# A change to a kernel

A Trainium2 kernel in raw Bass. Each change is traced through the code before it is run; then its result is given, and at the end why.

## The inputs

The reference program's inputs, by name, type and shape:

~~~text
x: float32 [8, 256, 512]
cond_2048: float32 [8, 512]
L0_cond_W_emb: float32 [512, 1024]
L0_cond_b_emb: float32 [1024]
L0_cond_g_norm: float32 [512]
L0_cond_W_qkv: float32 [512, 1536]
L0_cond_g_q: float32 [32]
L0_cond_g_k: float32 [32]
L0_cond_W_out: float32 [512, 512]
L1_cond_Wq: float32 [16, 256, 16]
L1_cond_Wk: float32 [16, 256, 16]
L1_cond_Wv: float32 [16, 256, 16]
L1_cond_Wo: float32 [256, 256]
~~~

## The kernel

This version passes the check below. Parts that the changes do not touch are left out, as marked.

~~~python
import concourse.bass as bass
from concourse import mybir
from contextlib import ExitStack
B, N, D, H, HD = 8, 256, 512, 16, 32
P = 128
NT = N // P
KC = D // P
G = 4
NG = H // G
NP = H // 2
S1, DK = 512, 16
ET, QT = N // P, S1 // P
SHIFT_ROW = 3 * HD
# ... lines 14 to 22 left out
MAX_T_SLOTS = {6: 1, 14: 0}
# ... lines 24 to 40 left out
def wait(eng, sem, value):
    if not isinstance(value, int) or value > 0:
        eng.wait_ge(sem, value)
def maxima_of(slot, k, batch, slots):
    heads = slots.get(slot, ())[k:k + 1] if batch is not None else ()
    return [h for h in heads if h is not None]
def settle(eng, count, batch):
    if not isinstance(batch, int):
        eng.sem_inc(count, 1)
def f32(ap):
    return ap.bitcast(F32)
def build(nc, x, cond, W_emb, b_emb, g_norm, W_qkv, g_q, g_k, W_out, L1_Wq, L1_Wk, L1_Wv, L1_Wo, out):
    ctx = ExitStack()
    with ctx:
        def sb(name, shape, dt=F32, where=ctx):
            return where.enter_context(nc.sbuf_tensor(name, shape, dt))
        def sem(name):
            return ctx.enter_context(nc.semaphore(name))
        wqkv_hi = sb("wqkv_hi", [P, KC, 3 * D], F32R)
        wqkv_lo = sb("wqkv_lo", [P, KC, 3 * D], F32R)
        wout_hi = sb("wout_hi", [P, KC, D], F32R)
        wout_lo = sb("wout_lo", [P, KC, D], F32R)
        ident_r = sb("ident_r", [P, P], F32R)
        ident = ident_r[:].bitcast(F32)
        gain_bc = sb("gain_bc", [P, HD])
        eps_col = sb("eps_col", [P, 1])
        cond_T = sb("cond_T", [P, B, KC])
        biasgain_T = sb("biasgain_T", [P, 12])
        mod_all = sb("mod_all", [P, B, 2 * KC])
        mod_cur = sb("mod_cur", [P, 2 * KC])
        wq1 = sb("wq1", [P, ET, 112])
# ... lines 72 to 86 stand in the diff
        k_stack = sb("k_stack", [SHIFT_ROW + 1, H, N], F32R)
        qk_raw = sb("qk_raw", [P, NT, 2, D])
        o_hi = sb("o_hi", [P, NG, N], F32R)
        o_lo = sb("o_lo", [P, NG, N], F32R)
        v_raw = sb("v_raw", [P, NT, D])
        e = [sb(f"e{k}", [P, NT, N]) for k in range(2)]
        head_ms = sb("head_ms", [P, 4, H])
        head_y = sb("head_y", [P, 4, H])
        head_t = sb("head_t", [P, H])
        x_in = sb("x_in", [P, NT, D])
        x_ms = sb("x_ms", [P, NT])
        x_y = sb("x_y", [P, NT])
        x_t = sb("x_t", [P, NT])
        xn_T = sb("xn_T", [P, KC, N])
        squares = [xn_T[:, 2 * k:2 * k + 2].rearrange("p c n -> p (c n)") for k in range(2)]
        xn_hi = sb("xn_hi", [P, KC, N], F32R)
        xn_lo = sb("xn_lo", [P, KC, N], F32R)
        v_pad = sb("v_pad", [P, NT, NP, PAIR])
        maxima = sb("maxima", [P, 2, NT, H // 2])
# ... lines 106 to 111 stand in the diff
        q1 = sb("q1", [96, S1], F32R)[:]
        k1 = sb("k1", [96, S1], F32R)[:]
        head1_T = sb("head1_T", [2 * DK, S1])[:]
        kv1 = sb("kv1", [112, S1])
        sums1 = kv1[0:4 * DK]
        v1 = sb("v1", [P, QT, P], F32R)
        e1 = [sb(f"e1_{k}", [P, S1]) for k in range(2)]
        min1 = sb("min1", [P, QT])
        e1_hi = sb("e1_hi", [P, QT, P], F32R)
        e1_lo = sb("e1_lo", [P, QT, P], F32R)
        def bank(name):
            return ctx.enter_context(nc.psum_tensor(name, [P, 512], F32))
        ps_logit = [bank(f"ps_logit{k}") for k in range(2)]
# ... lines 125 to 139 stand in the diff
            sem, ["p_proj1", "p_vT", "p_score1", "p_eT", "p_o1", "p_out1"])
        a_xms, a_xln, a_xy, a_xnT, a_raw, a_sq, a_ln, a_y, a_v, a_hi, a_stack, a_e, a_ohi = map(
            sem, ["a_xms", "a_xln", "a_xy", "a_xnT", "a_raw", "a_sq", "a_ln", "a_y", "a_v", "a_hi",
                  "a_stack", "a_e", "a_ohi"])
        a_oln, a_oy = map(sem, ["a_oln", "a_oy"])
        a_q1, a_vT, a_v1, a_e1, a_e1hi, a_sums = map(sem, ["a_q1", "a_vT", "a_v1", "a_e1", "a_e1hi", "a_sums"])
        v_ms, v_nt, v_y, v_qkn, v_stack, v_max, v_shift, v_oy, v_o, v_x1 = map(
            sem, ["v_ms", "v_nt", "v_y", "v_qkn", "v_stack", "v_max", "v_shift", "v_oy", "v_o",
                  "v_x1"])
        v_q1, v_k1, v_v1, v_score1, v_e1lo, v_head1, v_x2 = map(
            sem, ["v_q1", "v_k1", "v_v1", "v_score1", "v_e1lo", "v_head1", "v_x2"])
        g_mod, g_xhi, g_xlo, g_kgain, g_split, g_olo = map(
            sem, ["g_mod", "g_xhi", "g_xlo", "g_kgain", "g_split", "g_olo"])
        g_vpad, g_xn, g_x = map(sem, ["g_vpad", "g_xn", "g_x"])
        g_pad0, g_pad, g_k1hi, g_k1lo = map(sem, ["g_pad0", "g_pad", "g_k1hi", "g_k1lo"])
        passed_pool, passed_sp, passed_dve, passed_pe = map(
            sem, ["passed_pool", "passed_sp", "passed_dve", "passed_pe"])
        block = ctx.enter_context(nc.Block())
        def steps(eng, step):
# ... lines 159 to 162 left out
            with eng.Fori(2, B - 2) as i:
                step(i - 2, i - 1, i, i + 1, i + 2)
            step(B - 4, B - 3, B - 2, B - 1, None)
            step(B - 3, B - 2, B - 1, None, None)
            step(B - 2, B - 1, None, None, None)
            step(B - 1, None, None, None, None)
        @block.sync
        def _(sp):
            sp.dma_start(cond_in[:], cond).then_inc(s_cond, 16)
            sp.dma_start(rows_in[0:8, :], b_emb.rearrange("(c p) -> c p", p=P)).then_inc(s_rows, 16)
            sp.dma_start(rows_in[8:12, :], g_norm.rearrange("(c p) -> c p", p=P)).then_inc(s_rows, 16)
            w_emb_v = W_emb.rearrange("(c p) n -> p c n", p=P)
            def load_x(n):
                if not isinstance(n, int) or n > 0:
                    sp.wait_ge(p_xT, at(n, 2, 0))
                settle(sp, passed_sp, n)
# ... lines 179 to 185 stand in the diff
                sp.dma_start(gq_bc[:], g_q.partition_broadcast(P)).then_inc(s_gains, 16)
                sp.dma_start(gk_bc[:], g_k.partition_broadcast(P)).then_inc(s_gains, 16)
                sp.dma_start(w_out_in[:], W_out.rearrange("(c p) n -> p c n", p=P)).then_inc(s_wout, 16)
                for k in range(2):
                    sp.dma_start(wo1_in[k * DK:(k + 1) * DK],
                                 L1_Wo.rearrange("(j i) n -> i j n", i=DK)).then_inc(s_wo1, 16)
                for k, w in enumerate((L1_Wq, L1_Wk, L1_Wv)):
                    sp.dma_start(w1_in[:, k], w[1].rearrange("(e p) d -> p e d", p=P)).then_inc(s_w1, 16)
            def shift_rows(half, batch):
                wait(sp, v_shift, at(batch, 2, half + 1))
                settle(sp, passed_sp, batch)
                h0 = half * (H // 2)
                wait(sp, p_logit, at(batch, H, -(H // 2)) if half == 0 else at(batch, H, 0))
                settle(sp, passed_sp, batch)
                for t in range(NT):
                    sp.dma_start(
                        f32(q_stack[SHIFT_ROW:SHIFT_ROW + 1, h0:h0 + H // 2, t * P:(t + 1) * P]),
                        f32(shift_T[half][t * (H // 2):(t + 1) * (H // 2), :]),
                    ).then_inc(s_shift[half], 16)
            def step(r, l, b, f, n):
                if n is not None:
# ... lines 207 to 212 stand in the diff
                    wait(sp, v_k1, at(l, 1, 0))
                    settle(sp, passed_sp, l)
                    wait(sp, g_pad, at(l, 1, 0))
                    settle(sp, passed_sp, l)
                    sp.dma_start(mask_bc[:], cond[l].partition_broadcast(P)).then_inc(s_mask, 16)
                if r is not None:
                    sp.wait_ge(v_x2, at(r, 2, 2))
                    settle(sp, passed_sp, r)
                    sp.dma_start(out[r].rearrange("(t p) d -> p t d", p=P), x1[:]).then_inc(s_out, 16)
                if l is not None:
                    wait(sp, s_out, at(l, 16, 0))
                    settle(sp, passed_sp, l)
                    sp.dma_start(x1[:], x[l].rearrange("(t p) d -> p t d", p=P)).then_inc(s_resid, 16)
# ... lines 226 to 229 left out
            steps(sp, step)
            sp.wait_ge(s_out, 16 * B)
        @block.gpsimd
        def _(pool):
# ... lines 234 to 238 left out
            g.memset(v_pad[:], 0.0).then_inc(s_const, 1)
            pool.wait_ge(s_const, 5)
            g.affine_select(out=ident_r[:], in_=ident_zero, compare_op=ALU.not_equal, fill=1.0, base=0,
                            pattern=[[-1, P]], channel_multiplier=1).then_inc(s_ident, 1)
            for k in (2, 6):
                g.memset(v_pad[:, :, :, k * HD:(k + 1) * HD], 1.0).then_inc(s_const, 1)
            def copy(dst, src):
                return g.tensor_scalar(dst, src, 1.0, 0.0, ALU.mult, ALU.add)
            def gains():
                pool.wait_ge(s_gains, 32)
                g.tensor_tensor(gain_bc[:], gq_bc[:], gk_bc[:], ALU.mult).then_inc(s_gain, 1)
# ... lines 250 to 255 stand in the diff
                    g.tensor_tensor(block_c, block_c, ident, ALU.add).then_inc(s_wdiag, 1)
            def layer1_weights():
                pool.wait_ge(s_w1, 48)
                for k in range(3):
                    g.tensor_copy(wq1[:, :, 32 * k:32 * k + DK], w1_in[:, 0]).then_inc(s_w1sb, 1)
                    g.tensor_copy(wk1[:, :, 32 * k:32 * k + DK], w1_in[:, 1]).then_inc(s_w1sb, 1)
                g.tensor_copy(wq1[:, :, 96:96 + DK], w1_in[:, 2]).then_inc(s_w1sb, 1)
            def modulation(n):
                wait(pool, a_xnT, at(n, 4, 0))
                settle(pool, passed_pool, n)
                pool.wait_ge(s_mod, 2)
# ... lines 267 to 283 left out
            def x_split(n):
                pool.wait_ge(a_xnT, at(n, 4, 4))
                settle(pool, passed_pool, n)
                if not isinstance(n, int) or n > 0:
# ... lines 288 to 291 left out
                g.tensor_tensor(xn_lo[:], xn_T[:], f32(xn_hi[:]), ALU.subtract).then_inc(g_xlo, 1)
            def v_place(f, part):
                pool.wait_ge(a_v, at(f, 2, 2))
                settle(pool, passed_pool, f)
                wait(pool, p_o, at(f, H, -4) if part == 0 else at(f, H, 0))
                settle(pool, passed_pool, f)
                pairs = slice(0, 6) if part == 0 else slice(6, NP)
                for t in range(NT):
                    src = v_raw[:, t].rearrange("p (m k d) -> p m k d", k=2, d=HD)
                    for k in range(2):
                        ins = copy(v_pad[:, t, pairs, 4 * k * HD:(4 * k + 1) * HD], src[:, pairs, k])
                ins.then_inc(g_vpad, 1)
            def k_gain(f, t):
                pool.wait_ge(a_sq, at(f, 4, 2 * t + 2))
                k = qk_raw[:, t, 1].rearrange("p (h d) -> p h d", d=HD)
                gain = gain_bc[:].unsqueeze(1).to_broadcast([P, H, HD])
                g.tensor_tensor(k, k, gain, ALU.mult).then_inc(g_kgain, 1)
            def split(f, j):
# ... lines 310 to 314 left out
                g.tensor_tensor(dst[:, :, lo * HD:(lo + 1) * HD], val, f32(dst[:, :, 0:HD]),
                                ALU.subtract).then_inc(g_split, 1)
                copy(dst[:, :, again * HD:(again + 1) * HD], f32(dst[:, :, 0:HD])).then_inc(g_split, 1)
            def o_lo_part(b, grp):
                pool.wait_ge(a_ohi, at(b, NG, grp + 1))
                g.tensor_tensor(o_lo[:, grp], o_n[grp % 2][:], f32(o_hi[:, grp]), ALU.subtract).then_inc(g_olo, 1)
# ... lines 321 to 325 left out
                g.tensor_scalar(pad_bias[:], mask_bc[:], -1.0, 1.0, ALU.mult, ALU.add).then_inc(g_pad0, 1)
                pool.wait_ge(g_pad0, at(l, 1, 1))
                settle(pool, passed_pool, l)
                g.tensor_scalar(pad_bias[:], pad_bias[:], NEG, 0.0, ALU.mult, ALU.add).then_inc(g_pad, 1)
            def k1_split(l):
                pool.wait_ge(v_k1, at(l, 1, 1))
                settle(pool, passed_pool, l)
                copy(k1, kv1[0:96]).then_inc(g_k1hi, 1)
                pool.wait_ge(g_k1hi, at(l, 1, 1))
                g.tensor_tensor(k1[64:96], kv1[64:96], f32(k1[64:96]), ALU.subtract).then_inc(g_k1lo, 1)
                pool.wait_ge(g_k1lo, at(l, 1, 1))
# ... lines 337 to 343 stand in the diff
                for s in range(H):
                    if b is not None and s == 0:
                        v_place(b, 1)
                    if l is not None and s == 1:
                        o_lo_part(l, NG - 1)
                    if f is not None and s in (1, 3):
                        k_gain(f, s // 2)
                    if f is not None and s in HI_SLOTS:
                        split(f, HI_SLOTS[s])
                    if l is not None and s == 4:
                        mask_bias(l)
                    if l is not None and s == 9:
                        k1_split(l)
                    if b is not None and s in O_SPLIT_SLOTS:
                        o_lo_part(b, O_SPLIT_SLOTS[s])
                    if n is not None and s == 8 and not (isinstance(n, int) and n == 0):
                        x_normalise(n)
                        modulation(n)
                    if n is not None and s == 12:
# ... lines 363 to 378 stand in the diff
            def x_squares(n, t):
                act.wait_ge(s_x, at(n, 16, 16))
                wait(act, g_x, at(n, 2, 0))
                wait(act, v_ms, at(n, 4, 0))
                a.activation(xn_T[:, 2 * t:2 * t + 2].rearrange("p c n -> p (c n)"), x_in[:, t], ACT.Square,
                             scale=D ** -0.5, accum_out=x_ms[:, t:t + 1]).then_inc(a_xms, 1)
            def x_rsqrt(n):
                act.wait_ge(a_xms, at(n, 2, 2))
                wait(act, g_x, at(n, 2, 0))
                a.activation(x_y[:], x_ms[:], ACT.Ln, bias=eps_col[:]).then_inc(a_xln, 1)
                act.wait_ge(a_xln, at(n, 1, 1))
                a.activation(x_y[:], x_y[:], ACT.Exp, scale=-0.5).then_inc(a_xy, 1)
            def modulate(n, j):
                act.wait_ge(g_mod, at(n, 1, 1))
                act.wait_ge(p_xT, at(n, 2, j + 1))
                for c in (2 * j, 2 * j + 1):
                    a.activation(xn_T[:, c], ps_a[:, (c % 2) * N:(c % 2 + 1) * N], ACT.Identity,
                                 scale=mod_cur[:, c:c + 1], bias=mod_cur[:, KC + c:KC + c + 1]).then_inc(a_xnT, 1)
            def qk_out(f, j):
# ... lines 398 to 400 left out
                a.activation(qk_raw[:, t, k], ps_a[:], ACT.Copy).then_inc(a_raw, 1)
# ... lines 402 to 415 left out
            def qk_hi(f, j):
# ... lines 417 to 419 left out
                a.activation(qk_split[:, k, t, :, 0:HD], qk_raw[:, t, k].rearrange("p (h d) -> p h d", d=HD),
                             ACT.Copy).then_inc(a_hi, 1)
            def v_out(f, t):
                act.wait_ge(p_qkv, at(f, 6, 5 + t))
                wait(act, g_vpad, at(f, 2, 0))
                a.activation(v_raw[:, t], ps_a[:], ACT.Copy).then_inc(a_v, 1)
            def stack_out(f, j, ps):
                grp, k, t = j // 4, j // 2 % 2, j % 2
                dst = (q_stack, k_stack)[k]
                act.wait_ge(p_stack, at(f, 4 * NG, j + 1))
                a.activation(dst[0:SHIFT_ROW, grp * G:(grp + 1) * G, t * P:(t + 1) * P],
                             ps[0:SHIFT_ROW, :].rearrange("p (h n) -> p h n", h=G), ACT.Copy).then_inc(a_stack, 1)
            def exp(b, h):
                act.wait_ge(p_logit, at(b, H, h + 1))
                wait(act, p_o, at(b, H, h - 1))
                a.activation(e[h % 2][:].rearrange("p t n -> p (t n)"), ps_logit[h % 2][:],
                             ACT.Exp).then_inc(a_e, 1)
            def o_reciprocal(b, pair):
                grp, k = pair // 2, pair % 2
                act.wait_ge(p_o, at(b, H, 2 * pair + 2))
                wait(act, g_olo, at(b, NG, grp - 1))
                o = o_n[grp % 2][k * 2 * HD:(k + 1) * 2 * HD, :]
                a.activation(o, ps_o[2 * HD:4 * HD, 0:N], ACT.Ln).then_inc(a_oln, 1)
                act.wait_ge(a_oln, at(b, NP, pair + 1))
                a.activation(o, o, ACT.Exp, scale=-1.0).then_inc(a_oy, 1)
            def o_hi_part(b, grp):
                act.wait_ge(v_o, at(b, NP, 2 * grp + 2))
                wait(act, p_wout, at(b, 2, 0))
                a.activation(o_hi[:, grp], o_n[grp % 2][:], ACT.Copy).then_inc(a_ohi, 1)
            def q1_out(l):
                act.wait_ge(p_proj1, at(l, 2, 1))
                wait(act, p_score1, at(l, 4, 0))
                a.activation(q1, ps_c[0:96, :], ACT.Copy, scale=-(DK ** -0.5)).then_inc(a_q1, 1)
                wait(act, p_vT, at(l, 1, 0))
                a.activation(kv1[96:112], ps_c[96:112, :], ACT.Copy).then_inc(a_vT, 1)
            def v1_hi(l):
                act.wait_ge(p_vT, at(l, 1, 1))
                wait(act, p_o1, at(l, 4, 0))
                a.activation(v1[:, :, 0:DK], ps_b[:, 0:QT * DK].rearrange("p (t d) -> p t d", d=DK),
                             ACT.Copy).then_inc(a_v1, 1)
# ... lines 460 to 463 left out
            def e1_hi_out(l, q):
                act.wait_ge(p_eT, at(l, 4, q + 1))
                wait(act, p_o1, at(l, 4, q))
                a.activation(e1_hi[:].rearrange("p t n -> p (t n)"), ps_b[:], ACT.Copy).then_inc(a_e1hi, 1)
            def sums1_out(l, q):
                act.wait_ge(p_o1, at(l, 4, q + 1))
                if q == 0:
                    act.wait_ge(g_k1lo, at(l, 1, 1))
                a.activation(sums1[:, q * P:(q + 1) * P], ps_c[0:4 * DK, 0:P], ACT.Copy).then_inc(a_sums, 1)
            def step(r, l, b, f, n):
                if n is not None and isinstance(n, int) and n == 0:
# ... lines 475 to 483 stand in the diff
                    if s == 0 and l is not None:
                        o_reciprocal(l, NP - 1)
                    if b is not None and s % 2 == 0 and s >= 2:
                        o_reciprocal(b, s // 2 - 1)
                    if r is not None and s == 0:
                        sums1_out(r, 3)
                    if l is not None and s in PV1_SLOTS:
                        sums1_out(l, PV1_SLOTS[s])
                    if f is not None and QKV_SLOTS.get(s, 9) < 4:
                        qk_out(f, QKV_SLOTS[s])
                    if f is not None and 4 <= QKV_SLOTS.get(s, 9) < 6:
                        v_out(f, QKV_SLOTS[s] - 4)
                    if b is not None and s in STACK3_SLOTS:
                        stack_out(b, STACK3_SLOTS[s][0], ps_b)
# ... lines 498 to 510 left out
                    if f is not None and QKV_SLOTS.get(s, 9) < 4:
                        qk_square(f, QKV_SLOTS[s])
                    if l is not None and s == 1:
                        o_hi_part(l, NG - 1)
                    if f is not None and s in HI_SLOTS:
                        qk_hi(f, HI_SLOTS[s])
                    if b is not None and s in O_SPLIT_SLOTS:
                        o_hi_part(b, O_SPLIT_SLOTS[s])
                    if n is not None and not (isinstance(n, int) and n == 0):
                        if s in (5, 6):
                            x_squares(n, s - 5)
                        if s == 7:
# ... lines 523 to 528 stand in the diff
            v = nc.vector
            dve.wait_ge(s_condT, 1)
            v.tensor_copy(cond_T[:].rearrange("p b c -> p c b"),
                          ps_a[:, 0:KC * B].rearrange("p (c b) -> p c b", b=B)).then_inc(s_condT_sb, 1)
# ... lines 533 to 539 stand in the diff
                dve.wait_ge(s_mod_b, 1)
                v.tensor_scalar(mod_all[:, :, 0:KC], mod_all[:, :, 0:KC], 1.0, None, ALU.add).then_inc(s_mod, 1)
# ... lines 542 to 552 stand in the diff
                dve.wait_ge(s_wo1, 32)
# ... lines 554 to 561 stand in the diff
                v.scalar_tensor_tensor(out=t, in0=ms, scalar=EPS, in1=t, op0=ALU.add, op1=ALU.mult).then_inc(count, 1)
                dve.wait_ge(count, seen(2))
                v.tensor_scalar(t, t, -0.5, 1.5, ALU.mult, ALU.add).then_inc(count, 1)
                dve.wait_ge(count, seen(3))
                return v.tensor_tensor(y, y, t, ALU.mult)
            def mean_squares(f, j):
                dve.wait_ge(a_sq, at(f, 4, j + 1))
                v.tensor_reduce(head_ms[:, j], squares[j % 2].rearrange("p (h d) -> p h d", d=HD),
                                AX.X, ALU.add).then_inc(v_ms, 1)
            def qk_norm(f, j):
                t, k = j // 2, j % 2
# ... lines 573 to 579 left out
                v.tensor_tensor(val, val, head_y[:, j].unsqueeze(2).to_broadcast([P, H, HD]),
                                ALU.mult).then_inc(v_qkn, 1)
            def stack_out(f, j, ps):
                grp, k, t = j // 4, j // 2 % 2, j % 2
                dst = (q_stack, k_stack)[k]
                dve.wait_ge(p_stack, at(f, 4 * NG, j + 1))
                v.tensor_copy(dst[0:SHIFT_ROW, grp * G:(grp + 1) * G, t * P:(t + 1) * P],
                              ps[0:SHIFT_ROW, :].rearrange("p (h n) -> p h n", h=G)).then_inc(v_stack, 1)
            def row_max(b, h):
                dve.wait_ge(p_max, at(b, H, h + 1))
                v.tensor_reduce(maxima[:, h // 8, :, h % 8], ps_max[h % 2][:].rearrange("p (t n) -> p t n", t=NT),
                                AX.X, ALU.max).then_inc(v_max, 1)
            def shift_out(batch, half):
                dve.wait_ge(p_maxT, at(batch, 2, half + 1))
                wait(dve, s_shift[half], at(batch, 32, 0))
                v.tensor_scalar(shift_T[half][:], (ps_a, ps_b)[half][0:H, 0:P], -1.0, None, ALU.mult).then_inc(v_shift, 1)
            def o_norm(b, pair):
# ... lines 597 to 599 left out
                sums, dens = ps_o[0:2 * HD, 0:N], ps_o[2 * HD:4 * HD, 0:N]
# ... lines 601 to 606 left out
            def x1_out(l, t):
                dve.wait_ge(p_wout, at(l, 2, t + 1))
                dve.wait_ge(s_resid, at(l, 16, 16))
                v.tensor_tensor(x1[:, t], ps_c[:], x1[:, t], ALU.add).then_inc(v_x1, 1)
            def q1_lo(l):
                dve.wait_ge(a_q1, at(l, 1, 1))
                dve.wait_ge(a_vT, at(l, 1, 1))
                v.scalar_tensor_tensor(out=q1[32:64], in0=ps_c[32:64, :], scalar=-(DK ** -0.5),
                                       in1=f32(q1[32:64]), op0=ALU.mult, op1=ALU.subtract).then_inc(v_q1, 1)
            def k1_mask(l):
# ... lines 617 to 619 left out
                v.tensor_tensor(kv1[0:96], ps_b[0:96, :], mask_bc[0:96, :], ALU.mult).then_inc(v_k1, 1)
            def v1_lo(l):
                dve.wait_ge(a_v1, at(l, 1, 1))
                v.tensor_tensor(v1[:, :, DK:2 * DK], ps_b[:, 0:QT * DK].rearrange("p (t d) -> p t d", d=DK),
                                f32(v1[:, :, 0:DK]), ALU.subtract).then_inc(v_v1, 1)
            def score1(l, q):
# ... lines 626 to 629 left out
                v.tensor_tensor_reduce(out=e1[q % 2][:], in0=ps_c[:], in1=pad_bias[:], scale=1.0, scalar=3e38,
                                       op0=ALU.add, op1=ALU.min, accum_out=min1[:, q:q + 1]).then_inc(v_score1, 1)
            def e1_lo_out(l, q):
                dve.wait_ge(a_e1hi, at(l, 4, q + 1))
                v.tensor_tensor(e1_lo[:].rearrange("p t n -> p (t n)"), ps_b[:],
                                f32(e1_hi[:]).rearrange("p t n -> p (t n)"), ALU.subtract).then_inc(v_e1lo, 1)
            def head1_out(l, q):
                cols = slice(q * P, (q + 1) * P)
                dve.wait_ge(a_sums, at(l, 4, q + 1))
                wait(dve, p_out1, at(l, 2, 0))
                v.reciprocal(head1_T[:, cols], sums1[2 * DK:4 * DK, cols]).then_inc(v_head1, 1)
                dve.wait_ge(v_head1, at(l, 12, 3 * q + 1))
                v.tensor_tensor(head1_T[:, cols], head1_T[:, cols], sums1[0:2 * DK, cols], ALU.mult).then_inc(v_head1, 1)
                dve.wait_ge(v_head1, at(l, 12, 3 * q + 2))
                v.tensor_tensor(head1_T[:, cols], head1_T[:, cols], mask_bc[0:2 * DK, cols],
                                ALU.mult).then_inc(v_head1, 1)
            def x2_out(r, t):
                dve.wait_ge(p_out1, at(r, 2, t + 1))
                v.tensor_tensor(x1[:, t], (ps_b, ps_c)[t][:], x1[:, t], ALU.add).then_inc(v_x2, 1)
# ... lines 649 to 657 stand in the diff
                    for h in maxima_of(s, 0, f, MAX_SLOTS):
                        row_max(f, h)
                    if s == 6 and b is not None:
                        shift_out(b, 1)
                    if l is not None and s == 0:
                        o_norm(l, NP - 1)
                    if b is not None and s % 2 == 0 and s >= 2:
                        o_norm(b, s // 2 - 1)
                    if r is not None and s == 2:
                        head1_out(r, 3)
                    if f is not None and s in NORM_SLOTS:
                        qk_norm(f, NORM_SLOTS[s])
                    if f is not None and QKV_SLOTS.get(s, 9) < 4:
                        mean_squares(f, QKV_SLOTS[s])
                    if l is not None and s in WOUT_SLOTS:
                        x1_out(l, WOUT_SLOTS[s])
                    if r is not None and s == 3:
                        x2_out(r, 0)
                        x2_out(r, 1)
                    if l is not None:
                        if s == 9:
                            k1_mask(l)
                        if s == 10:
# ... lines 681 to 704 stand in the diff
            mm, tr = nc.tensor.matmul, nc.tensor.transpose
            pe.wait_ge(s_ident, 1)
            pe.wait_ge(s_cond, 16)
            pe.wait_ge(s_rows, 32)
            for c in range(KC):
                tr(ps_a[:, c * B:(c + 1) * B], cond_in[:, c * P:(c + 1) * P], ident[0:B, 0:B])
# ... lines 711 to 722 stand in the diff
                for n in range(part * half, (part + 1) * half):
# ... lines 724 to 730 stand in the diff
                freed[name] = (reader, value)
                return {"a": ps_a, "b": ps_b, "c": ps_c}[name]
            def x_T(n, j):
                ps = use("a", a_xnT, at(n, 4, 2 * j + 2))
                pe.wait_ge(g_x, at(n, 2, 2))
                for c in range(2):
                    for t in range(NT):
                        ins = tr(ps[:, c * N + t * P:c * N + (t + 1) * P],
                                 x_in[:, t, (2 * j + c) * P:(2 * j + c + 1) * P], ident)
                ins.then_inc(p_xT, 1)
            def qkv_product(f, j, part):
# ... lines 742 to 746 left out
                ins = product3(ps_a, xn_hi, xn_lo, wqkv_hi, wqkv_lo, slice(t * P, (t + 1) * P),
                               slice(k * D, (k + 1) * D), part)
                if part == 1:
                    ins.then_inc(p_qkv, 1)
            def out_product(l, t, part):
# ... lines 752 to 754 left out
                ins = product3(ps_c, o_hi, o_lo, wout_hi, wout_lo, slice(t * P, (t + 1) * P), slice(0, D), part)
                if part == 1:
                    ins.then_inc(p_wout, 1)
            def stack(f, j):
# ... lines 759 to 762 left out
                for h in range(G):
                    ins = tr(ps[0:SHIFT_ROW, h * P:(h + 1) * P].bitcast(F32R), qk_split[:, k, t, grp * G + h, :],
                             ident_r[:])
                ins.then_inc(p_stack, 1)
            def max_logits(b, h):
                wait(pe, v_max, at(b, H, h - 1))
                pe.wait_ge(a_stack, at(b, 8, 2 * (h // G + 1)))
                pe.wait_ge(v_stack, at(b, 8, 2 * (h // G + 1)))
                for t in range(NT):
                    ins = mm(ps_max[h % 2][:, t * N:(t + 1) * N], q_stack[0:SHIFT_ROW, h, t * P:(t + 1) * P],
                             k_stack[0:SHIFT_ROW, h, :], start=True, stop=True)
                ins.then_inc(p_max, 1)
            def max_T(batch, half):
                ps = use("ab"[half], v_shift, at(batch, 2, half + 1))
                pe.wait_ge(v_max, at(batch, H, (half + 1) * (H // 2)))
                tr(ps[0:H, 0:P], maxima[:, half].rearrange("p t h -> p (t h)"), ident).then_inc(p_maxT, 1)
            def logits(b, h):
                wait(pe, a_e, at(b, H, h - 1))
                pe.wait_ge(s_shift[h // 8], at(b, 32, 32))
                for t in range(NT):
                    ins = mm(ps_logit[h % 2][:, t * N:(t + 1) * N], k_stack[:, h, t * P:(t + 1) * P],
                             q_stack[:, h, :], start=True, stop=True)
                ins.then_inc(p_logit, 1)
            def weighted_v(b, h):
# ... lines 787 to 789 left out
                pe.wait_ge(a_e, at(b, H, h + 1))
                pe.wait_ge(g_vpad, at(b, 2, 1 if pair < 6 else 2))
                for t in range(NT):
                    lhsT = v_pad[:, t, pair, odd * ODD:odd * ODD + P]
                    ins = mm(ps_o[:, 0:N], lhsT, e[h % 2][:, t, :],
                             start=(odd == 0 and t == 0), stop=(odd == 1 and t == NT - 1))
                ins.then_inc(p_o, 1)
            def project1(l, k):
# ... lines 798 to 800 left out
                for t in range(ET):
                    ins = mm(ps[0:m, :], w[:, t, :], x1[:, t, :], start=(t == 0), stop=(t == ET - 1))
                ins.then_inc(p_proj1, 1)
            def v1_T(l):
# ... lines 805 to 807 left out
                for t in range(QT):
                    ins = tr(ps[:, t * DK:(t + 1) * DK], kv1[96:112, t * P:(t + 1) * P], ident[96:112, 96:112])
                ins.then_inc(p_vT, 1)
            def scores1(l, q):
# ... lines 812 to 814 left out
                mm(ps[:], q1[:, q * P:(q + 1) * P], k1, start=True, stop=True).then_inc(p_score1, 1)
            def e1_transposes(l, q):
                ps = use("b", v_e1lo, at(l, 4, q + 1))
                pe.wait_ge(a_e1, at(l, 4, q + 1))
                for t in range(QT):
                    ins = tr(ps[:, t * P:(t + 1) * P], e1[q % 2][:, t * P:(t + 1) * P], ident)
                ins.then_inc(p_eT, 1)
            def weighted_v1(l, q):
# ... lines 823 to 825 left out
                for t in range(QT):
                    mm(ps[:, 0:P], v1[:, t, :], e1_hi[:, t, :], start=(t == 0), stop=False)
                    ins = mm(ps[:, 0:P], v1[:, t, :], e1_lo[:, t, :], start=False, stop=(t == QT - 1))
                ins.then_inc(p_o1, 1)
            def out1(r, t):
                ps = use("bc"[t], v_x2, at(r, 2, t + 1))
                pe.wait_ge(v_head1, at(r, 12, 12))
                mm(ps[:], wo1[:, t * P:(t + 1) * P], head1_T, start=True, stop=True).then_inc(p_out1, 1)
            def step(r, l, b, f, n):
                if n is not None and isinstance(n, int) and n == 0:
                    modulation_product()
                if b is not None:
                    freed["a"] = (v_shift, at(b, 2, 1))
                if r is not None:
                    freed["b"] = (v_e1lo, at(r, 4, 4))
                    freed["c"] = (a_sums, at(r, 4, 3))
# ... lines 842 to 851 stand in the diff
                        if f is not None and s in QKV_SLOTS:
                            qkv_product(f, QKV_SLOTS[s], part)
                        if l is not None and s in WOUT_SLOTS:
                            out_product(l, WOUT_SLOTS[s], part)
                    def stacks(k):
                        if b is not None and s in STACK3_SLOTS:
                            stack(b, STACK3_SLOTS[s][k])
                        if f is not None and s in STACK_SLOTS:
                            stack(f, STACK_SLOTS[s][k])
                    def maxima_products(k):
# ... lines 862 to 865 left out
                    if b is not None:
                        logits(b, s)
                    if b is not None and s >= 1:
                        weighted_v(b, s - 1)
                    if l is not None and s == 0:
                        weighted_v(l, H - 1)
                    if b is not None and MAX_T_SLOTS.get(s) == 1:
                        max_T(b, 1)
                    products(0)
                    maxima_products(0)
                    if r is not None and s == 0:
# ... lines 877 to 882 stand in the diff
                    stacks(0)
                    if l is not None and s == 10:
                        v1_T(l)
                    if l is not None and s in E1T_SLOTS:
                        e1_transposes(l, E1T_SLOTS[s])
                    if r is not None and s == 3:
                        out1(r, 0)
                        out1(r, 1)
                    maxima_products(1)
                    if l is not None:
# ... lines 893 to 900 stand in the diff
_INS = ['x', 'cond_2048', 'L0_cond_W_emb', 'L0_cond_b_emb', 'L0_cond_g_norm', 'L0_cond_W_qkv', 'L0_cond_g_q',
        'L0_cond_g_k', 'L0_cond_W_out', 'L1_cond_Wq', 'L1_cond_Wk', 'L1_cond_Wv', 'L1_cond_Wo']
_OUT = ((B, N, D), 'float32')
def kernel(**inputs):
    import numpy as _np
    import concourse.bacc as _bacc
    from concourse import mybir as _mybir
    from concourse.bass_utils import run_bass_kernel_spmd as _run
    nc = _bacc.Bacc("TRN2", target_bir_lowering=False, num_devices=1)
    arrays, args = {}, []
# ... lines 911 to 919 left out
~~~

## The check

Each version is built for the chip and then run in the instruction-level simulator with its race detector on. The run must end, and the outputs must be finite and agree with the reference within bounds. A version can fail by a data race, a semaphore race, a deadlock, NaN or inf, wrong values, a read of memory that it has not written, or a refusal by the build. The simulator fills memory that was never written with NaN and refuses most reads of bytes that still belong to an earlier tile.

## Change 1, to the kernel above

~~~diff
--- before.py
+++ after.py
@@ -72,15 +72,13 @@
         wk1 = sb("wk1", [P, ET, 96])
         wo1 = sb("wo1", [2 * DK, N])[:]
         staging = ExitStack()
-        wo1_in = sb("wo1_in", [2 * DK, H, N], F32, staging)
-        w1_in = sb("w1_in", [P, 3, ET, DK], F32, staging)
         gq_bc = sb("gq_bc", [P, HD], F32, staging)
         gk_bc = sb("gk_bc", [P, HD], F32, staging)
-        w_out_in = sb("w_out_in", [P, KC, D], F32, staging)
         w_emb_in = sb("w_emb_in", [P, KC, 2 * D], F32, staging)
         w_qkv_in = sb("w_qkv_in", [P, KC, 3 * D], F32, staging)
         rows_in = sb("rows_in", [12, P], F32, staging)
         cond_in = sb("cond_in", [B, D], F32, staging)
+        mod_rows = sb("mod_rows", [B, 2 * D], F32, staging)
         staging.close()
         qk_split = sb("qk_split", [P, 2, NT, H, 3 * HD], F32R)
         q_stack = sb("q_stack", [SHIFT_ROW + 1, H, N], F32R)
@@ -106,6 +104,11 @@
         shift_T = [sb(f"shift_T{k}", [H, P], F32R) for k in range(2)]
         o_n = [sb(f"o_n{k}", [P, N]) for k in range(2)]
         ident_zero = o_n[0][:, 0:P]
+        late_staging = ExitStack()
+        wo1_in = sb("wo1_in", [2 * DK, H, N], F32, late_staging)
+        w_out_in = sb("w_out_in", [P, KC, D], F32, late_staging)
+        w1_in = sb("w1_in", [P, 3, ET, DK], F32, late_staging)
+        late_staging.close()
         x1 = sb("x1", [P, NT, D])
         mask_bc = sb("mask_bc", [P, S1])
         pad_bias = sb("pad_bias", [P, S1])
@@ -125,15 +128,17 @@
         ps_max = [bank(f"ps_max{k}") for k in range(2)]
         ps_o = bank("ps_o")
         ps_a, ps_b, ps_c = bank("ps_a"), bank("ps_b"), bank("ps_c")
-        s_cond, s_rows, s_wemb, s_wout, s_wo1, s_w1, s_gains = map(
-            sem, ["s_cond", "s_rows", "s_wemb", "s_wout", "s_wo1", "s_w1", "s_gains"])
+        s_cond, s_rows, s_wout, s_wo1, s_w1, s_gains = map(
+            sem, ["s_cond", "s_rows", "s_wout", "s_wo1", "s_w1", "s_gains"])
+        s_wemb = [sem(f"s_wemb{k}") for k in range(KC)]
         s_wqkv = [sem(f"s_wqkv{k}") for k in range(KC)]
         s_x, s_resid, s_mask, s_out = map(sem, ["s_x", "s_resid", "s_mask", "s_out"])
         s_shift = [sem(f"s_shift{k}") for k in range(2)]
         s_const, s_ident, s_condT, s_condT_sb, s_mod_ps, s_mod_b, s_mod, s_wsplit, s_w1sb, s_wo1sb, s_gain = map(
             sem, ["s_const", "s_ident", "s_condT", "s_condT_sb", "s_mod_ps", "s_mod_b", "s_mod", "s_wsplit",
                   "s_w1sb", "s_wo1sb", "s_gain"])
-        s_whi, s_ones, s_wdiag = sem("s_whi"), sem("s_ones"), sem("s_wdiag")
+        s_mod_rows, s_modT = sem("s_mod_rows"), sem("s_modT")
+        s_whi, s_ones, s_ones1, s_wdiag = sem("s_whi"), sem("s_ones"), sem("s_ones1"), sem("s_wdiag")
         p_xT, p_qkv, p_stack, p_max, p_maxT, p_logit, p_o, p_wout = map(
             sem, ["p_xT", "p_qkv", "p_stack", "p_max", "p_maxT", "p_logit", "p_o", "p_wout"])
         p_proj1, p_vT, p_score1, p_eT, p_o1, p_out1 = map(
@@ -179,7 +184,7 @@
                 sp.dma_start(x_in[:], x[n].rearrange("(t p) d -> p t d", p=P)).then_inc(s_x, 16)
             def load_weights():
                 for c in range(KC):
-                    sp.dma_start(w_emb_in[:, c], w_emb_v[:, c]).then_inc(s_wemb, 16)
+                    sp.dma_start(w_emb_in[:, c], w_emb_v[:, c]).then_inc(s_wemb[c], 16)
                 w_qkv_v = W_qkv.rearrange("(c p) n -> p c n", p=P)
                 for c in range(KC):
                     sp.dma_start(w_qkv_in[:, c], w_qkv_v[:, c]).then_inc(s_wqkv[c], 16)
@@ -207,6 +212,10 @@
                     load_x(n)
                     if isinstance(n, int) and n == 0:
                         load_weights()
+                if l is not None and isinstance(l, int) and l == 0:
+                    sp.wait_ge(s_wsplit, KC + 1)
+                    sp.wait_ge(s_wo1sb, 1)
+                    sp.wait_ge(s_w1sb, 7)
                 if l is not None:
                     wait(sp, v_head1, at(l, 12, 0))
                     settle(sp, passed_sp, l)
@@ -250,6 +259,12 @@
                 pool.wait_ge(s_gain, 1)
                 g.tensor_scalar(gain_bc[:], gain_bc[:], HD ** -0.5, 0.0, ALU.mult, ALU.add).then_inc(s_gain, 1)
                 pool.wait_ge(s_gain, 2)
+            def stack_ones():
+                pool.wait_ge(s_mod_ps, 2 * KC)
+                pool.wait_ge(s_wsplit, KC)
+                g.memset(f32(k_stack[SHIFT_ROW:SHIFT_ROW + 1, :, :]), 1.0).then_inc(s_ones, 1)
+                pool.wait_ge(s_ones, 1)
+            def out_diagonal():
                 pool.wait_ge(s_wout, 16)
                 for c in range(KC):
                     block_c = w_out_in[:, c, c * P:(c + 1) * P]
@@ -337,7 +352,7 @@
             def step(r, l, b, f, n):
                 if f is not None and isinstance(f, int) and f == 0:
                     gains()
-                    layer1_weights()
+                    stack_ones()
                 if n is not None and isinstance(n, int) and n == 0:
                     x_normalise(n)
                     modulation(n)
@@ -363,16 +378,18 @@
                         x_split(n)
                     if f is not None and s == PLACE_SLOT:
                         v_place(f, 0)
+                if f is not None and isinstance(f, int) and f == 0:
+                    out_diagonal()
+                    layer1_weights()
             steps(pool, step)
         @block.scalar
         def _(act):
             a = nc.scalar
             a.preload_act_table_set("natural_log_exp_and_others")
             act.wait_ge(s_const, 7)
-            def weights_hi():
-                for c in range(KC):
-                    act.wait_ge(s_wqkv[c], 16)
-                    a.activation(wqkv_hi[:, c], w_qkv_in[:, c], ACT.Copy).then_inc(s_whi, 1)
+            def weights_hi(c):
+                act.wait_ge(s_wqkv[c], 16)
+                a.activation(wqkv_hi[:, c], w_qkv_in[:, c], ACT.Copy).then_inc(s_whi, 1)
             def wout_hi_part():
                 act.wait_ge(s_wdiag, KC)
                 a.activation(wout_hi[:], w_out_in[:], ACT.Copy).then_inc(s_whi, 1)
@@ -475,9 +492,10 @@
                     x_squares(n, 0)
                     x_squares(n, 1)
                     x_rsqrt(n)
-                    weights_hi()
+                    weights_hi(0)
+                    weights_hi(1)
                 if f is not None and isinstance(f, int) and f == 0:
-                    wout_hi_part()
+                    act.wait_ge(s_gain, 2)
                 for s in range(H):
                     if b is not None:
                         exp(b, s)
@@ -523,6 +541,11 @@
                             x_rsqrt(n)
                     if n is not None and s in XT_SLOTS:
                         modulate(n, XT_SLOTS[s])
+                if n is not None and isinstance(n, int) and n == 0:
+                    weights_hi(2)
+                    weights_hi(3)
+                if f is not None and isinstance(f, int) and f == 0:
+                    wout_hi_part()
             steps(act, step)
         @block.vector
         def _(dve):
@@ -533,7 +556,11 @@
             v.tensor_copy(biasgain_T[:], ps_a[:, 64:76]).then_inc(s_condT_sb, 1)
             def all_modulations():
                 dve.wait_ge(s_condT_sb, 2)
-                dve.wait_ge(s_mod_ps, 1)
+                dve.wait_ge(s_mod_ps, 2 * KC)
+                for half in range(2):
+                    v.tensor_copy(mod_rows[:, half * D:(half + 1) * D],
+                                  (ps_b, ps_c)[half][0:B, :]).then_inc(s_mod_rows, 1)
+                dve.wait_ge(s_modT, 1)
                 v.tensor_tensor(mod_all[:].rearrange("p b c -> p c b"),
                                 ps_b[:, 0:2 * KC * B].rearrange("p (c b) -> p c b", b=B),
                                 biasgain_T[:, 0:8].unsqueeze(2).to_broadcast([P, 8, B]), ALU.add).then_inc(s_mod_b, 1)
@@ -542,11 +569,9 @@
                 dve.wait_ge(s_mod, 1)
                 v.tensor_tensor(mod_all[:, :, 0:KC], mod_all[:, :, 0:KC],
                                 biasgain_T[:, 8:12].unsqueeze(1).to_broadcast([P, B, KC]), ALU.mult).then_inc(s_mod, 1)
-            def weights_lo():
-                for c in range(KC):
-                    dve.wait_ge(s_whi, c + 1)
-                    v.tensor_tensor(wqkv_lo[:, c], w_qkv_in[:, c], f32(wqkv_hi[:, c]),
-                                    ALU.subtract).then_inc(s_wsplit, 1)
+            def weights_lo(c):
+                dve.wait_ge(s_whi, c + 1)
+                v.tensor_tensor(wqkv_lo[:, c], w_qkv_in[:, c], f32(wqkv_hi[:, c]), ALU.subtract).then_inc(s_wsplit, 1)
             def more_weights():
                 dve.wait_ge(s_whi, KC + 1)
                 v.tensor_tensor(wout_lo[:], w_out_in[:], f32(wout_hi[:]), ALU.subtract).then_inc(s_wsplit, 1)
@@ -554,8 +579,8 @@
                 v.tensor_reduce(wo1, wo1_in[:].rearrange("i j n -> i n j"), AX.X, ALU.add).then_inc(s_wo1sb, 1)
                 dve.wait_ge(s_wsplit, KC + 1)
                 dve.wait_ge(s_wo1sb, 1)
-                v.memset(f32(k_stack[SHIFT_ROW:SHIFT_ROW + 1, :, :]), 1.0).then_inc(s_ones, 1)
-                v.memset(f32(v1[:, :, 2 * DK:]), 1.0).then_inc(s_ones, 1)
+                dve.wait_ge(s_w1sb, 7)
+                v.memset(f32(v1[:, :, 2 * DK:]), 1.0).then_inc(s_ones1, 1)
             def newton(y, ms, t, count, seen):
                 v.tensor_tensor(t, y, y, ALU.mult).then_inc(count, 1)
                 dve.wait_ge(count, seen(1))
@@ -649,9 +674,10 @@
             def step(r, l, b, f, n):
                 if n is not None and isinstance(n, int) and n == 0:
                     all_modulations()
-                    weights_lo()
-                if f is not None and isinstance(f, int) and f == 0:
-                    more_weights()
+                    weights_lo(0)
+                    weights_lo(1)
+                    weights_lo(2)
+                    weights_lo(3)
                 for s in range(H):
                     for h in maxima_of(s, 0, b, MAX3_SLOTS):
                         row_max(b, h)
@@ -681,24 +707,26 @@
                             v1_lo(l)
                         if s in E1T_SLOTS:
                             e1_lo_out(l, E1T_SLOTS[s])
+                    if s == 14 and f is not None:
+                        shift_out(f, 0)
                     for h in maxima_of(s, 1, b, MAX3_SLOTS):
                         row_max(b, h)
                     for h in maxima_of(s, 1, f, MAX_SLOTS):
                         row_max(f, h)
                     if l is not None and s in SCORE1_SLOTS:
                         score1(l, SCORE1_SLOTS[s])
-                    if l is not None and s == 8:
-                        q1_lo(l)
-                    if s == 14 and f is not None:
-                        shift_out(f, 0)
                     if l is not None and s in (14, 15):
                         head1_out(l, s - 14)
                     if b is not None and s in STACK3_SLOTS:
                         stack_out(b, STACK3_SLOTS[s][1], ps_c)
                     if f is not None and s in STACK_SLOTS:
                         stack_out(f, STACK_SLOTS[s][1], ps_b if s < 12 else ps_a)
+                    if l is not None and s == 8:
+                        q1_lo(l)
                     if r is not None and s == 0:
                         head1_out(r, 2)
+                if f is not None and isinstance(f, int) and f == 0:
+                    more_weights()
             steps(dve, step)
         @block.tensor
         def _(pe):
@@ -711,12 +739,15 @@
             tr(ps_a[:, 64:76], rows_in[0:12, :], ident[0:12, 0:12]).then_inc(s_condT, 1)
             def modulation_product():
                 pe.wait_ge(s_condT_sb, 2)
-                pe.wait_ge(s_wemb, 16 * KC)
+                for c in range(KC):
+                    pe.wait_ge(s_wemb[c], 16)
+                    for half in range(2):
+                        mm((ps_b, ps_c)[half][0:B, :], cond_T[:, :, c], w_emb_in[:, c, half * D:(half + 1) * D],
+                           start=(c == 0), stop=(c == KC - 1)).then_inc(s_mod_ps, 1)
+                pe.wait_ge(s_mod_rows, 2)
                 for m in range(2 * KC):
-                    for c in range(KC):
-                        ins = mm(ps_b[:, m * B:(m + 1) * B], w_emb_in[:, c, m * P:(m + 1) * P], cond_T[:, :, c],
-                                 start=(c == 0), stop=(c == KC - 1))
-                ins.then_inc(s_mod_ps, 1)
+                    ins = tr(ps_b[:, m * B:(m + 1) * B], mod_rows[:, m * P:(m + 1) * P], ident[0:B, 0:B])
+                ins.then_inc(s_modT, 1)
             def product3(ps, a_hi_, a_lo_, w_hi_, w_lo_, toks, cols, part):
                 todo = [(a, w, c) for c in range(KC) for a, w in ((a_hi_, w_hi_), (a_lo_, w_hi_), (a_hi_, w_lo_))]
                 half = len(todo) // 2
@@ -724,7 +755,7 @@
                     a, w, c = todo[n]
                     ins = mm(ps[:], a[:, c, toks], w[:, c, cols], start=(n == 0), stop=(n == len(todo) - 1))
                 return ins
-            freed = {"a": (s_condT_sb, 2), "b": (s_mod_b, 1), "c": None}
+            freed = {"a": (s_condT_sb, 2), "b": (s_mod_b, 1), "c": (s_mod_rows, 2)}
             def use(name, reader, value):
                 if freed[name] is not None:
                     wait(pe, *freed[name])
@@ -842,10 +873,11 @@
                 if f is not None and isinstance(f, int) and f == 0:
                     pe.wait_ge(s_wsplit, KC)
                 if b is not None and isinstance(b, int) and b == 0:
-                    pe.wait_ge(s_ones, 2)
+                    pe.wait_ge(s_ones, 1)
                 if l is not None and isinstance(l, int) and l == 0:
                     pe.wait_ge(s_wsplit, KC + 1)
                     pe.wait_ge(s_w1sb, 7)
+                    pe.wait_ge(s_ones1, 1)
                     pe.wait_ge(s_wo1sb, 1)
                 for s in range(H):
                     def products(part):
@@ -877,6 +909,8 @@
                         weighted_v1(r, 3)
                     if l is not None and s in PV1_SLOTS:
                         weighted_v1(l, PV1_SLOTS[s])
+                    if f is not None and MAX_T_SLOTS.get(s) == 0:
+                        max_T(f, 0)
                     products(1)
                     if l is not None and s in PROJ1_SLOTS:
                         project1(l, PROJ1_SLOTS[s])
@@ -893,8 +927,6 @@
                         if s in SCORE1_SLOTS:
                             scores1(l, SCORE1_SLOTS[s])
                     stacks(1)
-                    if f is not None and MAX_T_SLOTS.get(s) == 0:
-                        max_T(f, 0)
                     if n is not None and s in XT_SLOTS:
                         x_T(n, XT_SLOTS[s])
             steps(pe, step)
~~~

### Trace

1. Hunks in order:
- `staging` loses `wo1_in`, `w1_in`, `w_out_in` and gains `mod_rows`.
- `late_staging` holds those three under `x1` and what follows.
- Semaphores: `s_wemb` becomes a list; `s_mod_rows`, `s_modT`, `s_ones1` are new.
- SP: per-chunk `s_wemb[c]`; three waits at l == 0.
- Pool: `stack_ones` memsets `k_stack` row 96; `out_diagonal` and `layer1_weights` go to the end of step f == 0.
- Act: `weights_hi(c)` is split; `wout_hi_part` goes to the end; a wait on `s_gain` 2 is added.
- DVE: modulation goes through `mod_rows`; `more_weights` moves to the end; `shift_out(f, 0)` moves earlier, `q1_lo` later.
- PE: new modulation product, initial `freed["c"]`, changed waits, `max_T(f, 0)` earlier in slot 14.

2. Does the first overlay hold? Bytes per partition: gq 0-128, gk 128-256, `w_emb_in` 256-16640, `w_qkv_in` 16640-41216, `rows_in` to 41728, `cond_in` to 43776, `mod_rows` to 47872. Over it lie `qk_split` 0-24576, `q_stack` to 40960, `k_stack` to 57344. The staging stays inside these, so the peak does not grow.

3. Can the Pool memset of `k_stack` row 96 hit live bytes? On partition 96 only the last 256 bytes of `w_qkv_in` (c = 3) overlap; `rows_in`, `cond_in` and `mod_rows` use partitions below 12. Pool first does `pool.wait_ge(s_wsplit, KC)`. The fourth increment follows DVE's subtract of chunk 3, which followed `s_whi` 4 and the DMA. A 4-byte SBUF memset on Pool is an ordinary operation. PE waits `s_ones` 1 at b == 0, before the first `logits`, the only matmul that reads row 96. Closed.

4. Act formerly waited on `s_wdiag` at f == 0; now only on `s_gain` 2. Who protects `qk_split`? gq and gk are read before `s_gain` reaches 1. `w_emb_in` is read by PE up to `s_mod_ps` 8; DVE waits 8, then `s_mod` leads to Pool's `g_mod`, and Act's `modulate(0)` waits `g_mod`. `w_qkv_in` is covered because PE waits `s_wsplit` 4 before the products that raise `p_qkv`, which lead to `qk_raw` and the later stages. `mod_rows` under `k_stack` rows 0-7 is read by transposes ending in `s_modT`, which DVE waits for; Act's write comes after `p_stack` from later PE work. All ordered.

5. Late overlay: `wo1_in` 0-16384, `w_out_in` to 24576, `w1_in` to 24960. Over it: `x1` 0-4096, `mask_bc` to 6144, `pad_bias` to 8192, `q1`, `k1`, `head1_T`, `kv1` to 16384, `v1` to 18432, `e1` to 22528, `min1` to 22544, `e1_hi` to 24608, `e1_lo` to 26656. Who writes first? DVE's ones memset on `v1` waits `s_wsplit` 5, `s_wo1sb` 1 and `s_w1sb` 7, thus after every reader of all three. SP waits the same three before the `mask_bc` and `x1` loads at l == 0. PE waits them too, so Act's `q1_out` and `kv1` follow through `p_proj1`. The `v1` ones are awaited by `s_ones1`. Closed.

6. Modulation. At c = 0..3 and two halves PE raises `s_mod_ps` to 8. Stationary `cond_T[:, :, c]` is [128, 8], moving [128, 512] fp32; each output is [8, 512], exactly one bank, in separate banks `ps_b` and `ps_c`, so each start flag clears only its own group. DVE waits 8 and copies 512 columns from each into `mod_rows`. PE waits `s_mod_rows` 2 before transposes overwrite `ps_b`. Transpose m turns `mod_rows[0:8, m*128:...]` into `ps_b[:, 8m:8m+8]`, m = 0..7, the same (c b) layout as the old product. `s_modT` 1 releases DVE. `freed["c"]` becomes (`s_mod_rows`, 2), which guards DVE's read of `ps_c`. The values match.

7. Does the startup order cycle? Act does `weights_hi(0)`, `(1)`, then the slots with `modulate(0)`, then `(2)`, `(3)`. DVE sits in `weights_lo(2)` meanwhile, but it has already issued all modulations, and Pool's `modulation(0)` needs only those. PE's `x_T(0)` needs `g_x` from Pool. So Act reaches chunk 3, `s_wsplit` reaches 4, and Pool's `stack_ones` and PE proceed. No cycle there.

8. End of f == 0: Pool raises `s_wdiag` 4 and `s_w1sb` 7 after its slots; Act waits 4, raises `s_whi` 5; DVE waits 5, raises `s_wsplit` 5. None of these slots needs SP's l == 0 step, which is two steps later. `s_whi` and `s_wsplit` each have a single incrementing engine in program order. Closed.

9. `q1_lo` now follows DVE's `stack_out` in slot 8. Can PE be held on `v_q1` before it makes that stack? The stack read by DVE there goes to `ps_b`, while `q1_lo` frees `ps_c`. Only a `stacks(0)` on `ps_c` could block, and Act's bank choice is in left-out lines. Nothing printed puts it there.

10. `max_T(f, 0)` in slot 14 now precedes `maxima_products(1)`, and waits `v_max` 8, so heads 0-7 must be produced by `maxima_products(0)` of slot 14 at the latest. DVE's `shift_out(f, 0)` likewise moved before its k = 1 `row_max`; both engines agree in order. If head 7 sat at slot 14, k = 1, both would block for good. `MAX_SLOTS` is left out; this stays open.

11. Bank `a` after the move: the next step sets `freed["a"] = (v_shift, at(b, 2, 1))`, which presumes `max_T` is the last user. A `stacks(1)` in slot 14 on `ps_a` would now come later. `use` orders it against `max_T` within the step. Its DVE reader would be skipped by the override, though `max_logits` of the next group waits `v_stack` and `a_stack` and may order it anyway. `STACK_SLOTS` is left out. `x_T` must be finished for `x_split` in slot 12, so it is probably not in slot 14.

12. The memory overlays, the modulation path and the startup waits all close. What remains is slot 14: a deadlock if head 7 is a k = 1 entry, less likely a race on `ps_a`. The printed lines show neither, and the DVE and PE moves match each other. The riskiest new access is the `late_staging` reuse, closed by SP's `sp.wait_ge(s_wsplit, KC + 1)` with its two companions. The forecast is a pass, with deadlock as the main alternative.

Verdict before the run: it passes the check (chance of passing: 69 in 100).

### Result

The version passed the check.

## Why change 1 passed

A near version failed with a data race:

~~~text
RaceCondition: Single-core race (core 0)
WRITE(qk_split) without proper synchronization with prior op READ(gq_bc) which is Pool instruction #24, but this WRITE is only synchronized with Pool instructions through #23.
Prior Instruction I-255 :  PL TensorTensor wait:S[s_gains]>=32 out=[dt.float32@gain_bc_set:[[32, 128], [1, 32]]] in=[dt.float32@gq_bc_set:[[32, 128], [1, 32]], dt.float32@gk_bc_set:[[32, 128], [1, 32]]] op=AluOpType.mult  update:S[s_gain]++1
Current Instruction I-731 : ACT Activation wait:S[v_qkn]>=1 out=[dt.float32r@qk_split_set:[[6144, 128], [96, 16], [1, 32]]] in=[dt.float32@qk_raw_set:[[2048, 128], [1, 512]], 0, 1, 0] func=ActivationFunctionType.Copy  update:S[a_hi]++1
~~~

From that version to this one:

~~~diff
--- before.py
+++ after.py
@@ -495,4 +495,6 @@
                     weights_hi(0)
                     weights_hi(1)
+                if f is not None and isinstance(f, int) and f == 0:
+                    act.wait_ge(s_gain, 2)
                 for s in range(H):
                     if b is not None:
~~~

The easiest place to break was the start of the overlay at f == 0. `gq_bc`, in `staging`, covers bytes 0 to 128 of each partition, and `qk_split` starts at byte 0. Pool reads it in `g.tensor_tensor(gain_bc[:], gq_bc[:], gk_bc[:], ALU.mult).then_inc(s_gain, 1)`; Act later writes `qk_split` in `qk_hi`.

In the passing kernel Act opened f == 0 with `wout_hi_part`, whose `act.wait_ge(s_wdiag, KC)` waits for Pool work issued after `pool.wait_ge(s_gain, 2)`. The change moves `wout_hi_part` to the end of the step, so that protection leaves the start. `act.wait_ge(s_gain, 2)` replaces it: the first of the two increments is attached to the reader of `gq_bc`.

The near version differs only in lacking that wait. Its message names exactly this pair: Act I-731 writes `qk_split` after `S[v_qkn]>=1`, but is ordered with Pool only through #23, while the read of `gq_bc`, I-255, is #24. The rule, from the message, is that a write on one engine needs a wait covering every earlier reader of the same bytes on another engine.

The second overlay, `late_staging`, is kept by the SP, PE and DVE waits for `s_wsplit`, `s_wo1sb` and `s_w1sb`. A simulator pass settles nothing about the chip: not run.

The trace in hindsight. The forecast was right. Step 4 decided it: it saw that Act's `s_wdiag` wait had become `s_gain` 2 and tied that to the reads of `gq_bc` and `gk_bc`, though it did not say that this wait alone orders the first `qk_split` write. Step 9 is too narrow: it says without condition that the stack DVE reads in slot 8 goes to `ps_b` and that only a `stacks(0)` could block, while the printed `stack_out(b, STACK3_SLOTS[s][1], ps_c)` reads `ps_c` if slot 8 is in `STACK3_SLOTS`. The byte ends 47872, 57344, 24960 and 26656 recount correctly. Steps 9, 10 and 11 rested on left-out lines: the bank of Act's stack, `MAX_SLOTS`, `STACK_SLOTS` and `STACK3_SLOTS`. The inference in step 11 about `x_T` and slot 12 was a guess. The pass settles the deadlock doubt of steps 9 and 10 and, in the simulator, the `ps_a` race doubt of step 11; the passing version has neither there.

To carry over. When a block that opens with a wait moves later on its engine, list the readers that this wait also covered, and check that each buffer placed over closed staging is first written after a wait reaching every one of them.
